# A change to a kernel

A Trainium2 kernel in raw Bass. Each change is traced through the code before it is run; then its result is given, and at the end why.

## The inputs

From the reference program:

~~~python
kernel_name = 'mk_adj_ffn_d2_adj_256_032f1b'
~~~

The reference program's inputs, by name, type and shape:

~~~text
x: float32 [128, 64, 256]
adj: int32 [128, 64, 64]
L0_gnn_W: float32 [256, 256]
L0_gnn_a: float32 [512, 1]
L0_ffn_router_w: float32 [8, 256]
L0_ffn_w1: float32 [8, 256, 256]
L0_ffn_b1: float32 [8, 256]
L0_ffn_w2: float32 [8, 256, 256]
L0_ffn_b2: float32 [8, 256]
L1_gnn_W: float32 [256, 256]
L1_gnn_a: float32 [512, 1]
L1_ffn_Wg: float32 [256, 8]
L1_ffn_bg: float32 [8]
L1_ffn_bias: float32 [8]
L1_ffn_W1: float32 [8, 256, 512]
L1_ffn_b1: float32 [8, 512]
L1_ffn_W2: float32 [8, 512, 256]
L1_ffn_b2: float32 [8, 256]
~~~

## The kernel

This version passes the check below. Parts that the changes do not touch are left out, as marked.

~~~python
import concourse.bass as bass
from concourse import mybir
from contextlib import ExitStack
F32 = mybir.dt.float32
F16 = mybir.dt.float16
BF16 = mybir.dt.bfloat16
I16 = mybir.dt.int16
I32 = mybir.dt.int32
U32 = mybir.dt.uint32
U8 = mybir.dt.uint8
ALU = mybir.AluOpType
ACT = mybir.ActivationFunctionType
# ... lines 13 to 15 left out
NODES = 64
D = 256
KC = D // P
TOKENS = GRAPHS * NODES
TILES = TOKENS // P
WA = D + 2
GT = 8
GROUPS = TILES // GT
# ... lines 24 to 26 left out
ST = SLOT // P
# ... lines 28 to 30 left out
BIG = [TOKENS * TOPK // SLOT // n for n in PHASES]
RUN = [n + MIXED for n in BIG]
KEYS = [n + ST * MIXED for n in BIG]
# ... lines 34 to 54 left out
def at(n):
    return n + AHEAD
def build(nc, x_in, adj, W_gnn, a_gnn, router, gate_b, gate_bias, w1, b1, w2, b2, out):
    ctx = ExitStack()
    with ctx:
        def sb(name, shape, dt=F32):
            return ctx.enter_context(nc.sbuf_tensor(name, shape, dt))
        def sem(name):
            return ctx.enter_context(nc.semaphore(name))
        def sem2(name):
            return [ctx.enter_context(nc.semaphore(f"{name}_{L}")) if single_layer.get(name, L) == L else None for L in range(2)]
# ... lines 66 to 90 left out
        minus_one = sb("minus_one", [P, 1])
        plus_one = sb("plus_one", [P, 1])
# ... lines 93 to 102 left out
        cols = sb("cols", [P, 22 * TILES])
# ... lines 104 to 131 left out
        elu_e = [carve(512) for _ in range(2)]
# ... lines 133 to 141 left out
        y32, yT, y16 = ring0[:, 0:8 * D], ring0[:, 8 * D:12 * D].bitcast(F16), ring0[:, 16 * D:32 * D].bitcast(F16)
# ... lines 143 to 164 left out
        bank = [ctx.enter_context(nc.psum_tensor(f"bank{k}", [P, 512], F32)) for k in range(8)]
        go = sem("go")
        pool_tick = sem("pool_tick")
        const_pool = sem("const_pool")
# ... lines 169 to 188 left out
        tables_ready, mask_ready, pool_diag, pool_rstd, scaled, split_done, yl_ready = by_pool = [sem2(n) for n in (
# ... lines 190 to 192 left out
        (act_diag, exp_done, PT_ev, Wh_ev, elu_exp, xT_ev, y_ready, high_ready, e2_ready, h_act, x_plus_y, yT_act, low_done, squares_done) = by_act = [sem2(n) for n in (
            "act_diag", "exp_done", "PT_ev", "Wh_ev", "elu_exp", "xT_ev", "y_ready",
            "high_ready", "e2_ready", "h_act", "x_plus_y", "yT_act", "low_done", "squares_done")]
        (combined, var_ready, rstd_ready, sm_ready, norm_ready, relu_added, x_done, rs2_ready, hi_ready, yT_ev, gap_ready,
         msum_ready, gates_ready, hot_ready, slots_ready, T_ev, h_high, h_split, o_ev, row_done, mean_ready) = by_dve = [sem2(n) for n in (
            "combined", "var_ready", "rstd_ready", "sm_ready", "norm_ready", "relu_added", "x_done", "rs2_ready", "hi_ready",
# ... lines 199 to 205 left out
        def loop_wait(eng, s, value):
            eng.wait_ge(s, value)
            eng.wait_ge(go, 1)
        def yT_copied(eng, L, i, q):
            if q % 4 == 3:
                loop_wait(eng, yT_act[L], at(i * 2 + q // 4 + 1))
            else:
                loop_wait(eng, yT_ev[L], at(i * 6 + q // 4 * 3 + q % 4 + 1))
        class Chain:
            def __init__(self, eng, s):
                self.eng, self.s, self.n, self.base = eng, s, 0, 0
            def mark(self, ins):
                ins.then_inc(self.s, 1)
                self.n += 1
                return self.n
            def wait(self, n=None):
                loop_wait(self.eng, self.s, self.base + (self.n if n is None else n))
# ... lines 223 to 239 left out
        def xs(t, n=1):
            return cut(X, t * D, n * D)
        def one(name, t, n=1):
            return cut(cols, names.index(name) * TILES + t, n)
        def bc(a, n):
            return a.rearrange("p (m one) -> p m one", one=1).to_broadcast([P, a.shape[1], n])
        def rows(a, n):
            return a.rearrange("p (one m) -> p one m", one=1).to_broadcast([P, n, a.shape[1]])
# ... lines 248 to 255 left out
        def of_slots(eng, table, L, slots, per):
# ... lines 257 to 260 left out
            first = f * KEYS[L] + (BIG[L] + ST * (r - BIG[L]) if mixed[0] else r)
            regs = slot_regs[eng, table.name][:len(slots) + sum(mixed)]
            eng.reg_load(regs, cut(table, first, len(regs)))
            values = iter([eng.snap(r, min_val=0, max_val=(E - 1) * per) for r in regs])
            return [(next(values), next(values)) if m else (next(values),) for m in mixed]
        def phase(s, L, more=0):
            return [(n // RUN[L], n % RUN[L]) for n in range(s, min(s + more, SLOTS[L]))]
        def all_slots(eng, L, table, per, ahead, slot, apart=()):
            def by_number(f, first, last):
                for s in range(f * RUN[L] + first, f * RUN[L] + last, SU):
# ... lines 271 to 273 left out
            for f in range(PHASES[L]):
# ... lines 275 to 277 left out
                with eng.Fori(begin, TURNS[L]) as i:
# ... lines 279 to 291 left out
        def Wh_bank(t):
            return bank[bank_of(t)][:, 0:WA]
        def bank_free(t):
            return max((u + 1 for u in range(t) if bank_of(u) == bank_of(t)), default=0)
        def s_of(g, j):
            return Wh[g % 2].rearrange("p (t c) -> p t c", c=WA)[:, :, D + j:D + j + 1].rearrange("p t one -> p (t one)")
        @block.sync
        def _(sp):
# ... lines 300 to 305 left out
            def load_gnn(L):
                for c in range(KC):
                    sp.dma_start(wg(L, c, 0, D), W_gnn[L][c * P:(c + 1) * P, :]).then_inc(gnn_in[L], 16)
                sp.dma_start(a_rows[:, L * 2 * D:(L + 1) * 2 * D],
                             a_gnn[L].rearrange("f one -> one f").to_broadcast([P, 2 * D])).then_inc(gnn_in[L], 16)
            def load_x(c):
                if c >= 4:
                    sp.wait_ge(x_loaded[c % 4], 16 * (c // 4))
                sp.dma_start(xs(4 * c, 4).rearrange("p (t d) -> p t d", d=D),
# ... lines 315 to 337 left out
            for k, v in enumerate((gate_b, gate_bias)):
                sp.dma_start(gb_bc[:, k * E:(k + 1) * E],
                             v.rearrange("(one e) -> one e", one=1).to_broadcast([P, E])).then_inc(small_in, 16)
            for L in range(2):
                F = HID[L]
# ... lines 343 to 350 left out
                def store_x(g):
                    sp.wait_ge(x_done[1], at(4 * g + 4))
                    sp.dma_start(rows_of()[:, g * GT:(g + 1) * GT, D:2 * D],
                                 xs(g * GT, GT).rearrange("p (t d) -> p t d", d=D)).then_inc(x_stored, 16)
                for g in range(GROUPS):
                    if L == 0:
                        if g + 2 < GROUPS:
# ... lines 358 to 364 left out
                if L == 1:
                    for k in range(2):
                        load_weights(E // 2, k)
                    store_x(GROUPS - 1)
                sp.wait_ge(E_mm[L], at(GROUPS))
                sp.dma_start(b2_bc[:], b2[L].rearrange("(one e) d -> one (e d)", one=1).to_broadcast([P, E * D])).then_inc(b2_in, 16)
                with sp.Fori(0, TILES // 16) as i:
                    for h in range(4):
                        sp.wait_ge(yl_ready[L], at(i * 8 + 2 * h + 2))
                        y4 = y16[:, 4 * h * 512:(4 * h + 4) * 512]
# ... lines 375 to 400 left out
        def _(pool):
            credit(pool, by_pool)
            n = 0
            def step(ins):
                nonlocal n
                n += 1
                ins.then_inc(const_pool, 1)
# ... lines 408 to 414 left out
            for t_, v in ((minus_one, -1.0), (plus_one, 1.0), (plus_two, 2.0), (same_graph, 0.0), (stacked_id, 0.0)):
# ... lines 416 to 421 left out
            def later_constants():
# ... lines 423 to 427 left out
                for t_, pat, base, cm in ((slot_key[0][:, 0:BIG[0]], [[1, BIG[0]]], 0, 0),
# ... lines 429 to 433 left out
                    ins = nc.gpsimd.iota(t_, pattern=pat, base=base, channel_multiplier=cm,
                                         allow_small_or_imprecise_dtypes=True)
                    step(ins)
                pool.sem_inc(const_ready, 1)
            def inverse_root(g):
                v, r, u = (one(n, g * GT, GT) for n in ("var", "rstd", "ta"))
                pool.wait_ge(var_ready[0], at(g + 1))
                for k in range(3):
                    step(nc.gpsimd.tensor_tensor(u, r, r, ALU.mult))
                    step(nc.gpsimd.tensor_tensor(u, u, v, ALU.mult))
                    step(nc.gpsimd.tensor_scalar(u, u, -0.5, 1.5, ALU.mult, ALU.add))
                    ins = nc.gpsimd.tensor_tensor(r, r, u, ALU.mult)
                    if k < 2:
                        step(ins)
                    else:
                        ins.then_inc(pool_rstd[0], 1)
            for L in range(2):
                F = HID[L]
                def cut_weights(e, k):
                    stage, hi, lo = weight_parts(L, e, k)
                    pool.wait_ge(weights_loaded[k][L], e * 16 + 16)
                    pool.sem_inc(pool_tick)
                    nc.gpsimd.tensor_scalar(stage, stage, WSCALE, None, ALU.mult).then_inc(scaled[L], 1)
                    loop_wait(pool, scaled[L], at(e * 4 + 2 * k + 1))
                    nc.gpsimd.tensor_copy(hi, stage).then_inc(scaled[L], 1)
                    loop_wait(pool, scaled[L], at(e * 4 + 2 * k + 2))
                    nc.gpsimd.tensor_tensor(lo, stage, hi, ALU.subtract).then_inc(split_done[L], 1)
                def no_edges(g):
                    pool.wait_ge(adj_loaded[g % 2], 16 * (g // 2) + 16)
                    nc.gpsimd.tensor_scalar(no_edge[:, g * 512:(g + 1) * 512], adj_sb[g % 2], 0, None, ALU.is_le).then_inc(mask_ready[L], 1)
                def diagonal(g):
                    pool.wait_ge(Wh_ev[L], at(GT * g + GT))
                    pool.wait_ge(E_mm[L], at(g))
                    nc.gpsimd.tensor_tensor(diag.rearrange("p (t j) -> p t j", t=GT), rows(stacked_id[:], GT),
                                            bc(s_of(g, 1), NODES), ALU.mult).then_inc(pool_diag[L], 1)
# ... lines 469 to 476 left out
                                in_offset=bass.IndirectOffsetOnAxis(ap=pos_i[k][:, t:t + 1].bitcast(U32), axis=0)
                            ).then_inc(y_gathered[t // 4 % 4], 16)
                def one_hot_rows():
                    for t_, n in ((lanes, P), (blocks, max(STILES))):
                        nc.gpsimd.iota(t_.rearrange("p (l t) -> p l t", t=2), pattern=[[1, n], [0, 2]], base=0, channel_multiplier=0,
                                       allow_small_or_imprecise_dtypes=True).then_inc(tables_ready[L], 1)
                def low_part(e, k):
# ... lines 484 to 489 stand in the diff
                    inverse_root(1)
# ... lines 491 to 504 stand in the diff
                    for g in range(GROUPS):
                        gather_outputs(g)
                        if g == 1:
                            one_hot_rows()
                        if g >= 3:
# ... lines 510 to 522 stand in the diff
                    cut_weights(GROUPS - 1, 0)
                    cut_weights(GROUPS - 1, 1)
                for h in range(4):
                    pool.wait_ge(y_stored[h][L], 16 + 16 * (TILES // 16))
                pool.wait_ge(slots_ready[L], at(1))
                def first_products(L, s):
                    if 3 <= s < RING:
# ... lines 530 to 572 left out
                else:
                    pool.wait_ge(x_stored, 16 * GROUPS)
# ... lines 575 to 596 left out
        def _(pe):
# ... lines 598 to 600 left out
            def column_sums(L):
                pe.wait_ge(gnn_in[L], 48)
                for c in range(KC):
                    last = mm(bank[4][:, 0:D], ones32[:], wg(L, c, 0, D), start=c == 0, stop=c == KC - 1)
                last.then_inc(setup_mm, 1)
            column_sums(0)
            def turn_router():
                pe.wait_ge(routers_in, 32)
                for c in range(KC):
                    last = nc.tensor.transpose(bank[4][:, D + c * E:D + (c + 1) * E], rt_rows[:, c * P:(c + 1) * P], ident[0:E, 0:E])
                last.then_inc(setup_mm, 1)
            def turn_x(L, n, q):
# ... lines 613 to 618 left out
                for a in range(2):
                    for c in range(KC):
                        last = nc.tensor.transpose(bank[q % 2][:, (2 * a + c) * P:(2 * a + c + 1) * P],
                                                   xs(n * GT + 2 * q + a)[:, c * P:(c + 1) * P], ident[:])
                last.then_inc(xT_mm[L], 1)
            def project(L, n, q):
                pe.wait_ge(xT_ev[L], at(4 * n + q + 1))
                for a in range(2):
                    t = GT * n + 2 * q + a
                    if bank_free(t):
                        pe.wait_ge(Wh_ev[L], at(bank_free(t)))
                    for c in range(KC):
                        b = (q % 2) * 512 + (2 * a + c) * P
                        last = mm(Wh_bank(t), xT[:, b:b + P], wg(L, c, 0, WA), start=c == 0, stop=c == KC - 1)
                    last.then_inc(Wh_mm[L], 1)
            def edges(L, n):
                pe.wait_ge((act_diag if L else pool_diag)[L], at(n + 1))
                pe.wait_ge(sm_ready[L], at(n))
                mm(bank[4][:], same_graph[:], diag, start=True, stop=False)
                mm(bank[4][:].rearrange("p (t j) -> p t j", t=GT), ident[:], bc(s1_up if L else s_of(n, 0), NODES),
                   start=False, stop=True).then_inc(E_mm[L], 1)
            def turn_probs(L, g):
                pe.wait_ge(norm_ready[L], at(g + 1))
                pe.wait_ge(PT_ev[L], at(g))
                for t in range(GT):
                    for r in range(2):
                        pr = slice(r * NODES, (r + 1) * NODES)
                        last = mm(bank[5][pr, t * NODES:(t + 1) * NODES], scores[pr, t * NODES:(t + 1) * NODES],
                                  ident[pr, pr], start=True, stop=True)
                last.then_inc(PT_mm[L], 1)
            def attend(L, g, q):
                pe.wait_ge(PT_ev[L], at(g + 1))
                pe.wait_ge(relu_added[L], at(4 * g + q - 1))
                for a in range(2):
                    j = 2 * q + a
                    last = mm(bank[6 + q % 2][:, a * D:(a + 1) * D], probsT[:, j * P:(j + 1) * P],
                              Wh[g % 2][:, j * WA:j * WA + D], start=True, stop=True)
                last.then_inc(H_mm[L], 1)
            for L in range(2):
                F = HID[L]
# ... lines 659 to 678 left out
                def turn_tokens(i, q):
                    pe.wait_ge(yl_ready[L], at(i * 8 + q + 1))
                    yT_copied(pe, L, i, q - 2)
                    for j in range(8):
                        last = nc.tensor.transpose(bank[q % 2][:, j * (P // 2):(j + 1) * (P // 2)].bitcast(F16),
                                                   y16[:, (8 * q + j) * P:(8 * q + j + 1) * P], ident16[:])
                    last.then_inc(yT_mm[L], 1)
                def logits(i, q):
                    p = i * 8 + q - 1
                    yT_copied(pe, L, i, q - 1)
                    for a in range(2):
                        for yh, kc in ((0, 0), (1, 0), (1, 1), (0, 1)):
                            n = E if yh else 2 * E
                            b = ((q - 1) % 2 * 8 + 4 * a + yh * KC + kc) * P
                            last = mm(cut(bank[2 + a], p * 2 * E, n), yT[:, b:b + P],
                                      rt16[:, (L * KC + kc) * 2 * E:(L * KC + kc) * 2 * E + n],
                                      start=(yh, kc) == (0, 0), stop=(yh, kc) == (0, 1))
                    last.then_inc(logit_mm[L], 1)
                for g in range(GROUPS):
                    n = g + 1
                    if n < GROUPS:
# ... lines 700 to 706 left out
                    if n < GROUPS:
                        project(L, n, 2)
                    attend(L, g, 0)
                    if n < GROUPS:
                        project(L, n, 3)
                    attend(L, g, 1)
                    if n == GROUPS:
                        turn_tokens(0, 0)
                    attend(L, g, 2)
                    if n < GROUPS:
# ... lines 717 to 727 left out
                with pe.Fori(1, TILES // 16) as i:
# ... lines 729 to 734 left out
                def low_part(j):
                    stage, hi, _ = weight_parts(1, E // 2 + j // 2, j % 2)
                    pe.wait_ge(high_ready[1], at(E + 1 + j + 1))
                    for h in range(2):
# ... lines 739 to 741 left out
                        mm(bank[(5, 6)[h]][:], ident[:], stage[:, half], start=True, stop=False)
                        mm(bank[(5, 6)[h]][:], minus16[:], hi[:, half], start=False, stop=True).then_inc(low_mm[1], 1)
                def ranks(f, picks):
                    pe.wait_ge(msum_ready[L], at(f + 1))
                    mm(bank[3 * f + 1][:], ones16[:], picks[:, 0:512], start=True, stop=True)
                    mm(bank[3 * f][:], behind16[:], picks[:, 0:512], start=True, stop=True).then_inc(rank_mm[L], 1)
# ... lines 748 to 758 left out
                for g in range(PAIRS // BATCH):
# ... lines 760 to 764 left out
                    for b in range(BATCH):
                        last = mm(bank[2][:, f * nt:f * nt + wide], hot(lane_hot[g % 2], P)[:, b // 2, :, b % 2],
                                  hot(block_hot[g % 2], wide)[:, b // 2, :, b % 2],
                                  start=g % batches == 0 and b == 0, stop=(g + 1) % batches == 0 and b == BATCH - 1)
                    last.then_inc(inv_mm[L], 1)
                def turn_over(s, u, i):
                    v = u % TURN[L]
                    if L == 0:
                        loop_wait(pe, gathered[u % SU], i * (16 * ST) + 16 * ST * (u // SU + 1))
# ... lines 774 to 777 left out
                    else:
                        loop_wait(pe, rows_in[u % RING], i * (16 * ST) + 16 * ST * (u // RING + 1))
                        source = [token_row(ST * (u % RING) + a, 0, D).bitcast(F16) for a in range(ST)]
                    for j in range(4):
                        for a in range(ST):
                            last = nc.tensor.transpose(bank[u % 2][:, (j * ST + a) * (P // 2):(j * ST + a + 1) * (P // 2)].bitcast(F16),
                                                       source[a][:, j * P:(j + 1) * P], ident16[:])
                    last.then_inc(T_mm[L], 1)
                def hidden(s, u, e):
                    loop_wait(pe, T_ev[L], at(s + 1))
                    width = SLOT // len(e)
                    for fc in range(FC):
                        for a, ea in enumerate(e):
                            n = 0
                            h0 = (fc % 2) * SLOT + a * width
                            hb = bank[2 + 2 * (u % 2) + fc // 2][:, h0:h0 + width]
                            for kc in range(KC):
                                for wh, yh in ((0, 0), (0, 1), (1, 0)):
                                    tb = ((u % 2) * 4 + yh * KC + kc) * SLOT + a * width
                                    last = mm(hb, w1_at(L, ea, wh, kc, fc), tT[:, tb:tb + width], start=n == 0, stop=n == 3 * KC - 1)
                                    n += 1
                    last.then_inc(h_mm[L], 1)
                def output(s, u, e):
                    pe.wait_ge(h_split[L], at(s + 1))
                    loop_wait(pe, o_ev[L], at(s - 1))
                    ob = [bank[6 + u % 2][:, a * D:(a + 1) * D] for a in range(ST)]
                    hb = (u % 2) * 4 * SLOT
                    for a in range(ST):
                        for fc in range(FC):
                            for n, (hsrc, wh) in enumerate(((hid_hi, 0), (hid_lo, 0), (hid_hi, 1))):
                                h0 = hb + fc * SLOT + a * P
                                last = mm(ob[a], hsrc[:, h0:h0 + P], w2_at(L, e[a % len(e)], wh, fc), start=fc == 0 and n == 0,
                                          stop=fc == FC - 1 and n == 2)
                    last.then_inc(o_mm[L], 1)
# ... lines 812 to 819 left out
                first = of_slots(pe, slot_block, L, phase(0, L, 2), 8 * F)
                turn_over(0, 0, 0)
                hidden(0, 0, first[0])
                turn_over(1, 1, 0)
                turn_over(2, 2, 0)
                hidden(1, 1, first[1])
                all_slots(pe, L, slot_block, 8 * F, 2, slot, (1,))
        @block.scalar
        def _(act):
            credit(act, by_act)
            A = nc.scalar.activation
            def copy_xT(L, n, q):
                act.wait_ge(xT_mm[L], at(4 * n + q + 1))
                act.wait_ge(Wh_mm[L], at(GT * n + 2 * q - 2))
                A(xT[:, (q % 2) * 512:(q % 2 + 1) * 512], bank[q % 2][:], ACT.Copy).then_inc(xT_ev[L], 1)
            def scale_rows(L, n, j):
                t = GT * n + j
                if j == 0:
                    act.wait_ge((rstd_ready if L else pool_rstd)[L], at(n + 1 + (L == 1 and n > 0)))
                    act.wait_ge(H_mm[L], at(4 * n - 4))
                if L == 1 and t == 4:
# ... lines 841 to 847 stand in the diff
                for j in range(GT):
                    A(diag[:, j * NODES:(j + 1) * NODES], stacked_id[:], ACT.Identity, scale=s_of(n, 1)[:, j:j + 1])
                A(s1_up, s_of(n, 0), ACT.Identity, bias=plus_two[:]).then_inc(act_diag[L], 1)
            def squares(g, h):
                act.wait_ge(mean_ready[1], at(2 * g + h + 1))
                act.wait_ge(squares_done[1], at(2 * g + h))
                for t in range(g * GT + 4 * h, g * GT + 4 * h + 4):
                    ins = A(squared[t % 4], xs(t), ACT.Square, bias=one("tb", t), accum_out=one("var", t))
                ins.then_inc(squares_done[1], 1)
            def exponent(L, g):
                act.wait_ge(sm_ready[L], at(g + 1))
                A(scores, scores, ACT.Exp).then_inc(exp_done[L], 1)
            def copy_probs(L, g):
                act.wait_ge(PT_mm[L], at(g + 1))
                act.wait_ge(H_mm[L], at(4 * g))
                for r in range(2):
                    pr = slice(r * NODES, (r + 1) * NODES)
                    ins = A(probsT.rearrange("p (t c) -> p t c", t=GT)[pr, :, r * NODES:(r + 1) * NODES],
                            bank[5][pr, :].rearrange("p (t j) -> p t j", t=GT), ACT.Copy)
                ins.then_inc(PT_ev[L], 1)
# ... lines 868 to 874 stand in the diff
                A(hi, stage, ACT.Copy, scale=WSCALE)
                A(stage, stage, ACT.Copy, scale=WSCALE).then_inc(high_ready[L], 1)
            for L in range(2):
                F = HID[L]
                FC = F // P
                if L == 1:
                    squares(0, 0)
# ... lines 882 to 891 left out
                if L == 1:
                    diagonal(L, 0)
                    squares(1, 0)
                    squares(1, 1)
                def normalise(i, q):
                    p = i * 4 + q
                    loop_wait(act, yl_ready[L], at(p - 3))
                    for a in range(2):
                        t = 2 * p + a
                        b = (2 * q + a) * D
                        ins = A(y32[:, b:b + D], xs(t), ACT.Identity, scale=one("rs2", t), bias=one("nm2", t))
                    ins.then_inc(y_ready[L], 1)
                for g in range(GROUPS):
                    n = g + 1
                    if n < GROUPS:
# ... lines 907 to 911 left out
                    if n == GROUPS:
                        act.wait_ge(rs2_ready[L], at(1))
# ... lines 914 to 917 left out
                    if n < GROUPS:
# ... lines 919 to 926 left out
                    if n == GROUPS:
                        normalise(0, 2)
                    if n < GROUPS:
# ... lines 930 to 932 left out
                    if n < GROUPS:
# ... lines 934 to 936 left out
                    if n == GROUPS:
                        normalise(0, 3)
                    if n < GROUPS and L == 1:
                        diagonal(L, n)
                    ahead = L == 1 and g + 2 < GROUPS
# ... lines 942 to 947 left out
                def copy_yT(i):
                    p = i * 4 - 1
                    loop_wait(act, yT_mm[L], at(p + 1))
                    loop_wait(act, logit_mm[L], at(p - 1))
                    A(yT[:, 1024:2048], bank[1][:].bitcast(F16), ACT.Copy).then_inc(yT_act[L], 1)
# ... lines 953 to 958 left out
                act.wait_ge(rs2_ready[L], at(2))
                with act.Fori(2, TILES // 8) as i:
                    four_pairs(i)
                copy_yT(TILES // 8)
                def copy_low(j):
                    _, _, lo = weight_parts(1, E // 2 + j // 2, j % 2)
                    for h in range(2):
                        act.wait_ge(low_mm[1], at(2 * j + h + 1))
                        A(lo[:, h * 512:(h + 1) * 512], bank[(5, 6)[h]][:], ACT.Copy, scale=WSCALE).then_inc(low_done[1], 1)
                if L == 1:
                    A(minus16[:], ident16[:], ACT.Copy, scale=-1.0 / WSCALE).then_inc(high_ready[1], 1)
                    act.wait_ge(logit_mm[1], at(TILES // 2))
                    for j in range(E):
# ... lines 972 to 977 left out
                        A(hi, stage, ACT.Copy, scale=WSCALE).then_inc(high_ready[1], 1)
                        if j:
                            copy_low(j - 1)
                    copy_low(E - 1)
                act.wait_ge(gap_ready[L], at(1))
                A(col["ta"], col["tb"], ACT.Exp).then_inc(e2_ready[L], 1)
                if L == 0:
# ... lines 985 to 991 stand in the diff
                    loop_wait(act, h_split[L], at(s - 1))
                    base = L * E * HID[0] // P
                    width = SLOT // len(e)
                    for fc in range(FC):
                        for a, ea in enumerate(e):
                            h0, b0 = ((u % 2) * 4 + fc) * SLOT + a * width, (fc % 2) * SLOT + a * width
                            ins = A(hid[:, h0:h0 + width], bank[2 + 2 * (u % 2) + fc // 2][:, b0:b0 + width],
                                    ACT.Gelu if L == 0 else ACT.Relu, bias=cut(b1T, ea * FC + (base + fc), 1), scale=1.0 / WSCALE)
                    ins.then_inc(h_act[L], 1)
# ... lines 1001 to 1009 left out
                first = of_slots(act, slot_expert, L, phase(0, L, 2), 1)
                for s in range(2):
                    activate(s, s, first[s])
                all_slots(act, L, slot_expert, 1, 2, slot)
        @block.vector
        def _(dve):
            credit(dve, by_dve)
            V = nc.vector
            ch = Chain(dve, own)
            tt, stt, ts = V.tensor_tensor, V.scalar_tensor_tensor, V.tensor_scalar
            stats3 = stats[:].rearrange("p (t s) -> p t s", s=6)
            def st(k):
                return stats3[:, :, k:k + 1].rearrange("p t one -> p (t one)")
            def router_setup():
                dve.wait_ge(routers_in, 32)
                dve.wait_ge(setup_mm, 3)
                ch.mark(V.tensor_copy(rt_sb[:, 0:KC * E], bank[4][:, D:D + KC * E]))
                ch.wait()
                ch.mark(ts(rt_sb[:], rt_sb[:], WSCALE, None, ALU.mult))
# ... lines 1029 to 1033 left out
                tt(rt16_3[:, :, E:2 * E], rt3, rt16_3[:, :, 0:E], ALU.subtract).then_inc(setup_dve, 1)
            def centre_weights(L):
                dve.wait_ge(setup_mm, 1 + 2 * L)
                for c in range(KC):
                    ch.mark(stt(wg(L, c, 0, D), bank[4][:, 0:D], -1.0 / D, wg(L, c, 0, D), ALU.mult, ALU.add))
                ch.wait()
                for c in range(KC):
                    for j in range(2):
                        ch.mark(stt(junk, wg(L, c, 0, D), 1.0, a_rows[:, (2 * L + j) * D:(2 * L + j + 1) * D], ALU.mult, ALU.mult,
# ... lines 1043 to 1047 left out
            def token_scales(L, first, n):
                a, b, c, d, v, r, u, m = (one(k, first, n) for k in ("mean", "tb", "tc", "td", "var", "rs2", "ta", "nm2"))
                sums = [cut(st(k), first, n) for k in (1, 2, 4, 5)]
                ch.wait()
                ch.mark(tt(b, sums[0], sums[2], ALU.subtract))
# ... lines 1053 to 1055 left out
                ch.mark(stt(d, b, 0.25, b, ALU.mult, ALU.mult))
                ch.mark(ts(c, c, 1.0 / D, EPS, ALU.mult, ALU.add))
                ch.wait()
                ch.mark(tt(v, c, d, ALU.add))
                ch.wait()
                ch.mark(ts(r.bitcast(I32), v.bitcast(I32), -0.5, float(ROOT_GUESS), ALU.mult, ALU.add))
                for k in range(3):
                    ch.wait()
                    ch.mark(tt(u, r, r, ALU.mult))
                    ch.wait()
                    ch.mark(stt(u, u, -0.5, v, ALU.mult, ALU.mult))
# ... lines 1067 to 1075 stand in the diff
                t0 = g * GT + 4 * h
                dve.wait_ge(x_plus_y[0], at(TILES // 8))
                dve.wait_ge(y_gathered[t0 // 4 % 4], 128 * (g // 2 + 1))
                for k in range(TOPK):
                    for t in range(t0, t0 + 4):
                        o = (TOPK * (t % (2 * GT)) + k) * D
                        ins = stt(xs(t), ring0[:, o:o + D], one(f"w{k + 1}", t), xs(t), ALU.mult, ALU.add,
                                  **(dict(accum_out=one("mean", t)) if k else {}))
                        if k:
                            ins.then_inc(combined[0], 1)
                    if k == 0:
                        ch.mark(ins)
                        ch.wait()
                dve.wait_ge(combined[0], at(t0 + 4))
                ts(one("tb", t0, 4), one("mean", t0, 4), -1.0 / D, None, ALU.mult).then_inc(mean_ready[1], 1)
# ... lines 1091 to 1095 left out
            def first_norm(L, g):
                ch.wait()
                b, c, d = (one(n, g * GT, GT) for n in ("tb", "tc", "td"))
                ch.mark(tt(b, cut(st(1), g * GT, GT), cut(st(4), g * GT, GT), ALU.subtract))
                ch.mark(tt(c, cut(st(2), g * GT, GT), cut(st(5), g * GT, GT), ALU.add))
                ch.wait()
                ch.mark(stt(d, b, 0.25, b, ALU.mult, ALU.mult))
                ch.wait()
                v, r = (one(n, g * GT, GT) for n in ("var", "rstd"))
                ch.mark(ts(c, c, 1.0 / D, EPS, ALU.mult, ALU.add))
# ... lines 1106 to 1108 left out
                ts(r.bitcast(I32), v.bitcast(I32), -0.5, float(ROOT_GUESS), ALU.mult, ALU.add).then_inc(var_ready[0], 1)
            def first_rstd(first, n):
                v, r_, u = (one(c, first, n) for c in ("var", "rstd", "ta"))
                dve.wait_ge(squares_done[1], at((first + n) // 4))
                ch.mark(ts(v, v, 1.0 / D, EPS, ALU.mult, ALU.add))
                ch.wait()
                ch.mark(ts(r_.bitcast(I32), v.bitcast(I32), -0.5, float(ROOT_GUESS), ALU.mult, ALU.add))
                for k in range(3):
# ... lines 1117 to 1119 left out
                    ch.mark(stt(u, u, -0.5, v, ALU.mult, ALU.mult))
                    ch.wait()
                    ins = stt(r_, u, 1.5, r_, ALU.add, ALU.mult)
                    if k < 2:
                        ch.mark(ins)
                ins.then_inc(rstd_ready[1], 1)
            def soft(L, g):
# ... lines 1127 to 1130 left out
                ch.mark(stt(scores, no_edge[:, g * 512:(g + 1) * 512], NEG_BIG, bank[4][:], ALU.mult, ALU.add))
                ch.wait()
                if L == 1:
                    ch.mark(stt(scores, scores, LEAK, scores, ALU.mult, ALU.max))
# ... lines 1135 to 1138 left out
                tt(s3, s3, bc(row_max, NODES), ALU.subtract).then_inc(sm_ready[L], 1)
            def normalise_probs(L, g):
                s3 = scores.rearrange("p (t j) -> p t j", t=GT)
                dve.wait_ge(exp_done[L], at(g + 1))
                ch.mark(V.tensor_reduce(row_sum, s3, AX.X, ALU.add))
                ch.wait()
                ch.mark(V.reciprocal(rinv, row_sum))
                ch.wait()
                tt(s3, s3, bc(rinv, NODES), ALU.mult).then_inc(norm_ready[L], 1)
# ... lines 1148 to 1154 stand in the diff
                dve.wait_ge(relu_added[L], at(4 * g + q + 1))
                stt(xs(t, 2), elu_e[q % 2], 1.0, xs(t, 2), ALU.min, ALU.add).then_inc(x_done[L], 1)
            def second_stats(L, g):
                dve.wait_ge(x_done[L], at(4 * g + 4))
                for t in range(g * GT, (g + 1) * GT):
                    bn(t)
            for L in range(2):
                F = HID[L]
# ... lines 1163 to 1178 left out
                y16_4 = y16.rearrange("p (t c) -> p t c", c=2 * D)
                y32_4 = y32.rearrange("p (t d) -> p t d", d=D)
                def cut_tokens(i, q, first):
                    p = i * 8 + q
                    v = (q - 2) % 2
                    if not (isinstance(p, int) and p >= TILES // 2):
                        if q % 2 == 0:
                            loop_wait(dve, y_stored[q // 2][L], 16 + i * 16)
                        loop_wait(dve, yT_mm[L], at(p - 7))
                        loop_wait(dve, y_ready[L], at(p + 1))
                        V.tensor_copy(y16_4[:, 2 * q:2 * q + 2, 0:D], y32_4[:, 2 * (q % 4):2 * (q % 4) + 2, :]).then_inc(hi_ready[L], 1)
                    if not (first and q < 2) and (q - 2) % 4 != 3:
                        loop_wait(dve, yT_mm[L], at(p - 1))
                        loop_wait(dve, logit_mm[L], at(p - 3))
                        V.tensor_copy(yT[:, v * 1024:(v + 1) * 1024], bank[v][:].bitcast(F16)).then_inc(yT_ev[L], 1)
                for g in range(GROUPS):
                    ahead = g + 2 < GROUPS
                    soft(L, g)
                    if L == 1 and g + 1 < GROUPS:
# ... lines 1198 to 1205 stand in the diff
                    if g == GROUPS - 1:
                        cut_tokens(0, 0, True)
                        cut_tokens(0, 1, True)
                    if g:
                        second_stats(L, g - 1)
                    if g == GROUPS - 2:
                        token_scales(L, 0, TILES - 2 * GT)
                    if L == 0:
# ... lines 1214 to 1230 stand in the diff
                        add_relu(L, g, 0)
                        if ahead:
                            add_outputs(g + 2, 1)
                        add_relu(L, g, 1)
                        add_exp(L, g, 0)
                        if g == GROUPS - 1:
                            cut_tokens(0, 2, True)
                        add_relu(L, g, 2)
                        add_exp(L, g, 1)
# ... lines 1240 to 1246 stand in the diff
                token_scales(L, TILES - 2 * GT, 2 * GT)
                ch.mark(V.memset(ex[:], 0.0))
                for q in range(5, 8):
                    cut_tokens(0, q, True)
                with dve.Fori(1, TILES // 16) as i:
                    for q in range(8):
                        cut_tokens(i, q, False)
# ... lines 1254 to 1257 left out
                dve.wait_ge(yl_ready[L], at(TILES // 2))
# ... lines 1259 to 1262 left out
                for a in range(2):
                    if L == 0:
                        ch.mark(ts(by_pair(lg2, a), by_pair(bank[2 + a][:], 1), 1.0 / WSCALE, None, ALU.mult))
                    else:
                        ch.mark(stt(by_pair(lg2, a), by_pair(bank[2 + a][:], 1), 1.0 / WSCALE, rows(gb_bc[:, 0:E], TILES // 2), ALU.mult, ALU.add))
                ch.wait()
                for a in range(2):
                    ch.mark(stt(by_pair(lg, a), by_pair(bank[2 + a][:], 0), 1.0 / WSCALE, by_pair(lg2, a), ALU.mult, ALU.add))
# ... lines 1271 to 1274 left out
                for src, mx, M in ((lg, "m1", M1), (lg2, "m2", M2)):
# ... lines 1276 to 1287 left out
                    if M is M1:
                        ch.mark(stt(lg2, M1, -3.0e38, lg, ALU.mult, ALU.add))
                        ch.wait()
                tt(col["tb"], col["m2"], col["m1"], ALU.subtract).then_inc(gap_ready[L], 1)
# ... lines 1292 to 1307 left out
                for f in range(ph):
                    dve.wait_ge(rank_mm[L], at(f + 1))
                    ch.mark(V.tensor_copy(et(big_a[f]), bank[3 * f + 1][:].rearrange("p (t e) -> p e t", e=E)))
# ... lines 1311 to 1314 left out
                for f in range(ph):
                    ch.mark(ts(of(count_i, f).rearrange("p (e one) -> p e one", one=1), et(big_b[f])[:, :, TILES - 1:TILES],
                               float(P - 1), None, ALU.add))
                ch.wait()
                ch.mark(ts(by_f(units_i)[:, :, 0:E], by_f(count_i), SLOT.bit_length() - 1, None, ALU.arith_shift_right))
                ch.mark(ts(by_f(units_i)[:, :, E:2 * E], by_f(count_i), P.bit_length() - 1, 1, ALU.arith_shift_right, ALU.bitwise_and))
# ... lines 1321 to 1325 left out
                ch.mark(tt(units_from, units_to, units, ALU.subtract))
                ch.mark(ts(by_f(smalls_at), by_f(units_to)[:, :, E - 1:E], float(SLOT), float(big * SLOT), ALU.mult, ALU.max))
                ch.mark(ts(by_f(limit), by_f(units_to)[:, :, 0:E], float(SLOT), None, ALU.mult))
                ch.wait()
                ch.mark(ts(by_f(adj_e), by_f(units_from)[:, :, 0:E], float(SLOT), None, ALU.mult))
                ch.mark(stt(by_f(jump), by_f(units_from)[:, :, E:2 * E], float(P), by_f(limit), ALU.mult, ALU.subtract))
# ... lines 1332 to 1334 left out
                for f in range(ph):
                    ch.mark(ts(of(jump, f), of(jump, f), smalls_at[:, f:f + 1], None, ALU.add))
                ch.wait()
                for f in range(ph):
                    ch.mark(tt(et(big_a[f]), et(big_a[f]), bank[3 * f][:].rearrange("p (t e) -> p e t", e=E), ALU.add))
# ... lines 1340 to 1360 left out
                else:
                    ch.mark(V.tensor_copy(pos_i[0], places[:, 0:TILES]))
                    ch.mark(ts(pos_i[1], places[:, TILES:PAIRS], float(RUN[1] * SLOT), None, ALU.add))
                ch.wait()
                ch.mark(ts(tmp_i[0], pos_both[:], P - 1, None, ALU.bitwise_and))
                ch.mark(ts(tmp_i[1], pos_both[:], 7, None, ALU.arith_shift_right))
                if L == 1:
                    ch.mark(ts(place_code[:], places[:, 0:TILES], float(PLACE_CODE), None, ALU.add))
# ... lines 1369 to 1372 left out
                def gate_values(w1, w2):
                    dve.wait_ge(e2_ready[L], at(1))
                    ch.mark(ts(col["tc"], col["ta"], 1.0, None, ALU.add))
# ... lines 1376 to 1381 left out
                for g in range(PAIRS // BATCH):
# ... lines 1383 to 1388 left out
                    def numbers(a, first, n):
                        return a[:, 2 * first:2 * (first + n)].rearrange("p (one l t) -> p one l t", one=1, t=2).to_broadcast([P, BATCH // 2, n, 2])
                    def per_pair(a, n):
                        return a.rearrange("p (c one t) -> p c one t", one=1, t=2).to_broadcast([P, BATCH // 2, n, 2])
# ... lines 1393 to 1412 left out
                row0 = lambda a, n: a[0:1, :].rearrange("p (one e) -> p one e", one=1).to_broadcast([1, n, E])
                key = lambda n: slot_key[L][0:1, 0:n].rearrange("p (s one) -> p s one", one=1).to_broadcast([1, n, E])
# ... lines 1415 to 1418 left out
                for f in range(ph):
                    ch.mark(ts(of(small_to, f)[0:1, :], smalls_at[0:1, f:f + 1].to_broadcast([1, E]), 1.0 / P, float(-ST * big), ALU.mult, ALU.add))
# ... lines 1421 to 1427 left out
                for f in range(ph):
                    ch.mark(tt(cs[f], row0(of(small_to, f), E), key(E), ALU.is_le))
                    ch.mark(stt(late[f], late[f], float(E), late[f], ALU.is_lt, ALU.mult))
# ... lines 1431 to 1433 left out
                codes = bank[2][:, 0:nt * (2 * ph - 1)].bitcast(I32)
                ts(gather_row[:, 0:nt].bitcast(I32), codes[:, 0:nt], 16, TOKENS - 1, ALU.arith_shift_right, ALU.bitwise_and).then_inc(slots_ready[L], 1)
# ... lines 1436 to 1441 left out
                ch.mark(ts(slot_expert[:, 0:ph * keys], to_slot, float(E - 1), None, ALU.min))
                ch.mark(ts(slot_block[:, 0:ph * keys], to_slot, float(E - 1), float(8 * F), ALU.min, ALU.mult))
# ... lines 1444 to 1447 left out
                if L == 1:
                    ts(early_row.bitcast(I32), codes[:, nt:nt + ST * EARLY], 16, TOKENS - 1, ALU.arith_shift_right,
                       ALU.bitwise_and).then_inc(slots_ready[L], 1)
                    ts(gather_row[:, nt:2 * nt].bitcast(I32), codes[:, 2 * nt:3 * nt], 16, PLACE_CODE - 1, ALU.arith_shift_right, ALU.bitwise_and)
                    ts(scatter_row[:, nt:2 * nt].bitcast(I32), codes[:, nt:2 * nt], 16, FIRST_CODE + TOKENS, ALU.arith_shift_right,
                       ALU.bitwise_xor).then_inc(slots_ready[L], 1)
                def copy_T(s, u):
                    loop_wait(dve, T_mm[L], at(s + 1))
                    loop_wait(dve, h_mm[L], at(s - 1))
                    V.tensor_copy(tT[:, (u % 2) * 4 * SLOT:(u % 2 + 1) * 4 * SLOT], bank[u % 2][:].bitcast(F16)).then_inc(T_ev[L], 1)
                def cut_hidden(s, u):
                    loop_wait(dve, h_act[L], at(s + 1))
                    loop_wait(dve, o_mm[L], at(s - 1))
                    hb = (u % 2) * 4 * SLOT
                    V.tensor_copy(hid_hi[:, hb:hb + FC * SLOT], hid[:, hb:hb + FC * SLOT]).then_inc(h_high[L], 1)
                    loop_wait(dve, h_high[L], at(s + 1))
                    tt(hid_lo[:, hb:hb + FC * SLOT], hid[:, hb:hb + FC * SLOT], hid_hi[:, hb:hb + FC * SLOT], ALU.subtract).then_inc(h_split[L], 1)
                def copy_out(s, u, i, e):
                    loop_wait(dve, o_mm[L], at(s + 1))
                    if L == 0:
                        loop_wait(dve, stored[u % SU], i * 16 + 16 * (u // SU + 1))
                    width = ST * D // len(e)
                    for a, ea in enumerate(e):
                        o0 = u % SU * ST * D + a * width
                        ins = stt(o_sb[:, o0:o0 + width].rearrange("p (a d) -> p a d", d=D),
                                  bank[6 + u % 2][:, a * width:(a + 1) * width].rearrange("p (a d) -> p a d", d=D), 1.0 / WSCALE,
                                  rows(cut(b2_bc, ea * D, D), ST // len(e)), ALU.mult, ALU.add)
                    ins.then_inc(o_ev[L], 1)
                def add_to_row(s, u, i, f):
                    j = u % RING
                    loop_wait(dve, o_ev[L], at(s + 1))
                    loop_wait(dve, rows_in[j], i * (16 * ST) + 16 * ST * (u // RING + 1))
                    for a in range(ST):
                        o0 = (u % SU * ST + a) * D
                        k = ST * j + a
                        ins = stt(token_row(k, D, D), o_sb[:, o0:o0 + D], token_row(k, 2 * D + f, 1), token_row(k, D, D), ALU.mult, ALU.add)
                    ins.then_inc(row_done[L], 1)
# ... lines 1485 to 1525 left out
~~~

## The check

Each version is built for the chip and then run in the instruction-level simulator with its race detector on. The run must end, and the outputs must be finite and agree with the reference within bounds. A version can fail by a data race, a semaphore race, a deadlock, NaN or inf, wrong values, a read of memory that it has not written, or a refusal by the build. The simulator fills memory that was never written with NaN and refuses most reads of bytes that still belong to an earlier tile. The race detector takes semaphore waits and drains, with what follows from them, as order. Queue order serves between TensorE's matmuls and transposes, except in the row-tile case below; on another engine it does not order a compute instruction's write after an earlier compute instruction's read, whatever the distance. It also counts as data races, when nothing orders them, two engines on one PSUM bank and 32-partition quadrant, reads included; two matmuls from different row tiles of one tiling mode into one bank and quadrant; and two Pool instructions in which different Q7 cores both read or both write the same 16 partitions, the cores being counted from each operand's start partition. A wait on an engine's compute instruction covers its earlier compute instructions. Most reads of SBUF or PSUM bytes last written under another tensor's name are refused, padding included.

## Change 1, to the kernel above

~~~diff
--- before.py
+++ after.py
@@ -484,6 +484,16 @@
                     stage, hi, lo = weight_parts(L, e, k)
                     pool.wait_ge(high_ready[L], at(e * 2 + k + 1))
                     nc.gpsimd.tensor_tensor(lo, stage, hi, ALU.subtract).then_inc(split_done[L], 1)
+                y16_4 = y16.rearrange("p (t c) -> p t c", c=2 * D)
+                y32_4 = y32.rearrange("p (t d) -> p t d", d=D)
+                def low_tokens(i, q):
+                    loop_wait(pool, hi_ready[L], at(i * 8 + q + 1))
+                    nc.gpsimd.tensor_tensor(y16_4[:, 2 * q:2 * q + 2, D:2 * D], y32_4[:, 2 * (q % 4):2 * (q % 4) + 2, :],
+                                            y16_4[:, 2 * q:2 * q + 2, 0:D], ALU.subtract).then_inc(yl_ready[L], 1)
+                def add_elu(g, q):
+                    t = g * GT + 2 * q
+                    pool.wait_ge(relu_added[0], at(4 * g + q + 1))
+                    nc.gpsimd.tensor_tensor(xs(t, 2), xs(t, 2), elu_e[q % 2], ALU.add).then_inc(x_done[0], 1)
                 if L == 0:
                     inverse_root(0)
                     no_edges(0)
@@ -491,14 +501,29 @@
                     diagonal(0)
                     no_edges(1)
                     later_constants()
-                    for g in range(1, GROUPS):
-                        diagonal(g)
-                        if g + 1 < GROUPS:
-                            inverse_root(g + 1)
-                        if g + 1 < GROUPS:
-                            no_edges(g + 1)
-                        cut_weights(g - 1, 0)
-                        cut_weights(g - 1, 1)
+                    for g in range(GROUPS):
+                        n = g + 1
+                        if g and n < GROUPS:
+                            inverse_root(n)
+                        if g:
+                            add_elu(g - 1, 3)
+                        if g and n < GROUPS:
+                            no_edges(n)
+                        if g:
+                            cut_weights(g - 1, 0)
+                            cut_weights(g - 1, 1)
+                        if n == GROUPS:
+                            low_tokens(0, 0)
+                            low_tokens(0, 1)
+                        add_elu(g, 0)
+                        add_elu(g, 1)
+                        if n < GROUPS:
+                            diagonal(n)
+                        else:
+                            low_tokens(0, 2)
+                        add_elu(g, 2)
+                    add_elu(GROUPS - 1, 3)
+                    low_tokens(0, 3)
                 else:
                     for u in range(SU):
                         pool.wait_ge(stored[u], 16 + 16 * (SLOTS[0] // SU))
@@ -510,13 +535,11 @@
                             low_part((g - 3) // 2, (g - 3) % 2)
                     for g in range(GROUPS - 3, GROUPS):
                         low_part(g // 2, g % 2)
-                y16_4 = y16.rearrange("p (t c) -> p t c", c=2 * D)
-                y32_4 = y32.rearrange("p (t d) -> p t d", d=D)
-                with pool.Fori(0, TILES // 16) as i:
+                for q in range(0 if L else 4, 8):
+                    low_tokens(0, q)
+                with pool.Fori(1, TILES // 16) as i:
                     for q in range(8):
-                        loop_wait(pool, hi_ready[L], at(i * 8 + q + 1))
-                        nc.gpsimd.tensor_tensor(y16_4[:, 2 * q:2 * q + 2, D:2 * D], y32_4[:, 2 * (q % 4):2 * (q % 4) + 2, :],
-                                                y16_4[:, 2 * q:2 * q + 2, 0:D], ALU.subtract).then_inc(yl_ready[L], 1)
+                        low_tokens(i, q)
                 if L == 0:
                     pool.wait_ge(setup_dve, 2)
                     one_hot_rows()
@@ -841,7 +864,7 @@
                     act.wait_ge(rstd_ready[1], at(2))
                 act.wait_ge(Wh_mm[L], at(t + 1))
                 A(Wh[n % 2][:, j * WA:(j + 1) * WA], Wh_bank(t), ACT.Identity,
-                  scale=one("rstd", t), bias=minus_one[:]).then_inc(Wh_ev[L], 1)
+                  scale=one("rstd", t), bias=(minus_one if L else plus_one)[:]).then_inc(Wh_ev[L], 1)
             def diagonal(L, n):
                 act.wait_ge(Wh_ev[L], at(GT * n + GT))
                 act.wait_ge(E_mm[L], at(n))
@@ -868,7 +891,7 @@
             def exp_of_rows(L, g, q):
                 act.wait_ge(H_mm[L], at(4 * g + q + 1))
                 act.wait_ge(x_done[L], at(4 * g + q - 1))
-                A(elu_e[q % 2], bank[6 + q % 2][:], ACT.Exp, bias=plus_one[:]).then_inc(elu_exp[L], 1)
+                A(elu_e[q % 2], bank[6 + q % 2][:], ACT.Exp, bias=(plus_one if L else minus_one)[:]).then_inc(elu_exp[L], 1)
             def high_part(L, e, k):
                 stage, hi, _ = weight_parts(L, e, k)
                 act.wait_ge(weights_loaded[k][L], e * 16 + 16)
@@ -985,7 +1008,7 @@
                     with act.Fori(0, TILES // 8) as i:
                         for v in range(8):
                             t = i * 8 + v
-                            ins = A(xs(t), xs(t), ACT.Identity, scale=one("rstd", t), bias=one("nm2", t))
+                            ins = A(xs(t), xs(t), ACT.Identity, scale=one("rstd", t), bias=one("nmr", t))
                         ins.then_inc(x_plus_y[L], 1)
                 def activate(s, u, e):
                     loop_wait(act, h_mm[L], at(s + 1))
@@ -1067,9 +1090,13 @@
                     ch.wait()
                     ch.mark(stt(r, u, 1.5, r, ALU.add, ALU.mult))
                 ch.wait()
-                if L == 0:
+                last = stt(m, a, -0.5, r, ALU.mult, ALU.mult)
+                if L == 0:
+                    ch.mark(last)
                     ch.mark(ts(one("rstd", first, n), r, 1.0, None, ALU.add))
-                stt(m, a, -0.5, r, ALU.mult, ALU.mult).then_inc(rs2_ready[L], 1)
+                    ch.wait()
+                    last = ts(one("nmr", first, n), m, -1.0, None, ALU.add)
+                last.then_inc(rs2_ready[L], 1)
             def bn(t):
                 ch.mark(V.bn_stats(stats[:, t * 6:(t + 1) * 6], xs(t)))
             def add_outputs(g, h):
@@ -1148,7 +1175,10 @@
             def add_relu(L, g, q):
                 t = g * GT + 2 * q
                 dve.wait_ge(elu_exp[L], at(4 * g + q + 1))
-                stt(xs(t, 2), bank[6 + q % 2][:], -1.0, xs(t, 2), ALU.max, ALU.add).then_inc(relu_added[L], 1)
+                if L == 0:
+                    stt(elu_e[q % 2], elu_e[q % 2], 1.0, bank[6 + q % 2][:], ALU.min, ALU.max).then_inc(relu_added[L], 1)
+                else:
+                    stt(xs(t, 2), bank[6 + q % 2][:], -1.0, xs(t, 2), ALU.max, ALU.add).then_inc(relu_added[L], 1)
             def add_exp(L, g, q):
                 t = g * GT + 2 * q
                 dve.wait_ge(elu_exp[L], at(4 * g + q + 1))
@@ -1198,8 +1228,8 @@
                         first_rstd((g + 1) * GT, GT)
                     if g:
                         add_relu(L, g - 1, 3)
-                    if g:
-                        add_exp(L, g - 1, 2 + (L == 0))
+                    if g and L == 1:
+                        add_exp(L, g - 1, 2)
                     normalise_probs(L, g)
                     if g and L == 1:
                         add_exp(L, g - 1, 3)
@@ -1214,17 +1244,14 @@
                         if ahead:
                             first_stats(L, g + 2, 0)
                         add_relu(L, g, 0)
-                        add_exp(L, g, 0)
                         if ahead:
                             first_stats(L, g + 2, 1)
                         add_relu(L, g, 1)
-                        add_exp(L, g, 1)
                         if ahead:
                             first_norm(L, g + 2)
                         if g == GROUPS - 1:
                             cut_tokens(0, 2, True)
                         add_relu(L, g, 2)
-                        add_exp(L, g, 2)
                     else:
                         if ahead:
                             add_outputs(g + 2, 0)
@@ -1240,7 +1267,7 @@
                 add_relu(L, GROUPS - 1, 3)
                 if L == 1:
                     add_exp(L, GROUPS - 1, 2)
-                add_exp(L, GROUPS - 1, 3)
+                    add_exp(L, GROUPS - 1, 3)
                 cut_tokens(0, 3, True)
                 second_stats(L, GROUPS - 1)
                 cut_tokens(0, 4, True)
~~~

### Trace

**Step 1. The hunks in order.**
- Pool: `low_tokens` (`hi_ready` to `yl_ready`) becomes a function. `add_elu` is new: `relu_added[0]`, `elu_e`, `xs`, `x_done[0]`. The layer-0 Pool loop is rebuilt around it.
- Pool: token block i=0 is peeled, and `Fori` starts at 1.
- ACT: the bias of `Wh` in layer 0 goes from -1 to +1.
- ACT: the bias of the exponent in layer 0 goes from +1 to -1.
- ACT: the `x_plus_y` pass takes bias `nmr` in place of `nm2`.
- DVE: `token_scales` also writes `nmr`.
- DVE: `add_relu` in layer 0 works in place on `elu_e` from bank 6/7.
- DVE: the `add_exp` calls of layer 0 go.

**Step 2. Arithmetic of layer 0.** Softmax rows sum to 1, so `Wh`+1 gives H+1 in bank 6/7. `exp(bank - 1)` is e^H. `stt(elu_e, elu_e, 1.0, bank, ALU.min, ALU.max)` gives max(min(e^H, 1), H+1). For H=2 that is max(1, 3)=3, which is ELU+1. For H=-1 it is max(0.368, 0)=0.368, and ELU+1 is 0.368. Since e^H ≥ H+1, this holds everywhere. x therefore carries +1.

**Step 3. Where does the +1 leave?** `normalise` uses x·rs2 + nm2 with nm2 = -mean·r from the same shifted x, so y is unaffected. The pass `A(xs(t), ..., scale=rstd, bias=nmr)` with `rstd`=r+1 gives (x+1)(r+1) - mean'·r - 1 = x + y. The -1 in `nmr` removes exactly the shift. `store_x` runs only for L=1.

**Step 4. The score columns D and D+1 also get the bias.** The sum s1+s2 moves from -2 to +2 in layer 0. A softmax ignores a constant, but a leaky step would not. The printed step `stt(scores, scores, LEAK, scores, ...)` stands under `if L == 1`, and only layer 1 corrects with `plus_two`; its bias is unchanged. Before the change layer 0 ran 2 too low with no printed correction, which fits a layer 0 with no leak. Lines 1135 to 1138 are left out, so a compensating constant there cannot be excluded. The printed lines show none.

**Step 5. New names and operands.** `one("nmr", ...)` needs the name in a list that is left out; `cols` stays at 22·TILES, and nothing printed contradicts the name. The in-place `stt` has one SBUF and one PSUM tensor input, [P,512] each, fp32. Pool's add has only SBUF operands of 512 columns. Legal. `minus_one` and `plus_one` are both written by Pool before `inverse_root(0)`. The first `Wh` eviction waits for `pool_rstd` at(1), a later Pool instruction, so both constants are covered.

**Step 6. `nmr` order on DVE.** `ch.mark(last)` and `ch.mark(ts(rstd))` are followed by `ch.wait()`, then `nmr` is written and increments `rs2_ready`. ACT has waited for `rs2_ready` at(1) and at(2), covering m, rstd and nmr of both calls. Closed.

**Step 7. `elu_e` with two buffers.** For (g=0, q=0): ACT writes and increments `elu_exp` to at(1), DVE rewrites after that wait, and Pool reads after `relu_added` at(1). ACT's q=2 waits for `x_done` at(1), which is Pool's add 0. For g=3, q=1, `exp_of_rows` waits for at(12), which covers adds 0 to 11, while the previous user of buffer 1 is add 11. For g=7, q=3 it waits for at(30), covering add 29, the previous user. PE reuses bank 6+q%2 after `relu_added` two back; that DVE instruction now does the final read, and ACT's read precedes it through `elu_exp`. Closed.

**Step 8. x rows.** The earlier readers of x in group g are DVE's `first_stats` and PE's `turn_x`. Both precede `relu_added` in the wait chain (`H_mm`, `elu_exp`, DVE's earlier instructions). `second_stats` waits for `x_done` at(4g+4), all four Pool adds. The removed `add_exp` calls took waits on `relu_added`; `add_elu` carries that wait now.

**Step 9. `x_done[0]` has two incrementers: the DVE credit and Pool.** Is that a semaphore race? Pool's first increment follows `relu_added[0]` at(1), which DVE gives only after its credits at the block's start. The body of `credit` is not printed, but it is called first. The increments are ordered.

**Step 10. Deadlock, early trips.** `cut_weights(GROUPS - 1)` with e as expert suggests eight groups. Pool g=0: adds 0 and 1, `diagonal(1)`, add 2. `diagonal(1)` needs `Wh_ev` at(16), thus ACT past at most the exponents of group 0; the last of these, q=3, waits for `x_done` at(2), given before the diagonal. `pool_rstd` at(2) comes from `inverse_root(1)`, ahead of the loop. Pool g=1: `inverse_root(2)` waits for `var_ready` at(3), from DVE's `first_norm(L, 2)` in its trip 0, before `add_relu(0, 2)`. Add (0,3) needs `add_relu(0, 3)`, behind `soft(1)`, which needs the second diagonal and `no_edges(1)`; both are already issued.

**Step 11. Middle trip g=4.** The order is diagonal(4), add (3,2), inverse_root(5), add (3,3), no_edges(5), cut_weights(3), add (4,0). DVE's `second_stats(3)` needs add (3,3), which stands before `cut_weights`. Add (4,0) now stands behind the weights load of expert 3. SP's waits there are left out, but the old code also placed `cut_weights(3)` before diagonal(5), so that load could not depend on diagonal(5).

**Step 12. Last trip g=7.** PE's `turn_tokens(0, 0)` stands before `attend(7, 2)` and waits for `yl_ready` at(1). Pool gives it after add (6,3) and `cut_weights(6)`, from `hi_ready` at(1), where DVE's cut 0 precedes `add_relu(7, 0)`. `low_tokens(0, 2)` waits for cut 2, placed after `add_relu(7, 1)`, which needs normalise(0,2). If ACT first stands at exponent (7,2) or (7,3), it needs adds (7,0) or (7,1), both ahead of `low_tokens(0, 2)`. `low_tokens(0, 3)` follows add (7,3); DVE's cut 3 follows `add_relu(7, 3)`. No cycle.

**Step 13. Token counts.** Layer 0 runs q=0,1,2,3, then 4..7; layer 1 runs 0..7; then i=1..3. `yl_ready` still rises by 8 per i. Buffer reuse in y32 (`normalise` at(p-3)) and y16 (`y_stored`) is unchanged, since Pool follows `hi_ready`.

**Step 14. Weighing.** The riskiest new access is Pool's read of `elu_e` against ACT's rewrite; `act.wait_ge(x_done[L], at(4 * g + q - 1))` closes it. The open points are the unseen score lines and the `nmr` name. The forecast is that the version passes.

Verdict before the run: it passes the check (chance of passing: 82 in 100).

### Result

The version failed with a data race.

~~~text
RaceCondition: Single-core race (core 0)
READ(cols) without proper synchronization with prior op WRITE(cols) which is Pool instruction #61, but this READ is only synchronized with Pool instructions through #57.
Prior Instruction I-687 :  PL TensorTensor wait:S[var_ready_0]>=19 out=[dt.float32@cols_set+336:[[1408, 128], [1, 8]]] in=[dt.float32@cols_set+80:[[1408, 128], [1, 8]], dt.float32@cols_set+80:[[1408, 128], [1, 8]]] op=AluOpType.mult  update:S[const_pool]++1
Current Instruction I-689 :  PL TensorTensor wait:S[const_pool]>=3 out=[dt.float32@cols_set+336:[[1408, 128], [1, 8]]] in=[dt.float32@cols_set+336:[[1408, 128], [1, 8]], dt.float32@cols_set+1232:[[1408, 128], [1, 8]]] op=AluOpType.mult  update:S[const_pool]++1
~~~

## Trying a fix

The message sets two Pool multiplies of `inverse_root` against each other: I-687 writes `u` at `cols_set+336`, and I-689 reads it after waiting only for `const_pool` >= 3. `inverse_root` is nested beside `step`, whose `nonlocal n` counts every Pool step since the constants. The rebuilt loop's `n = g + 1` stands in that same outer scope, so it resets the counter. At g=1 it is 2; the first step of `inverse_root(2)` makes it 3, a count long passed, though the wait line in `step` is left out and only likely uses `n`. The 11 steps also leave `n` at 13, so `no_edges(n)` is skipped and `low_tokens(0, 2)` replaces `diagonal(n)`. A repair must keep the loop's group number out of `n`. Renaming it cures every use; moving `n = g + 1` would not.

~~~diff
--- before.py
+++ after.py
@@ -503,21 +503,21 @@
                     later_constants()
                     for g in range(GROUPS):
-                        n = g + 1
-                        if g and n < GROUPS:
-                            inverse_root(n)
+                        following = g + 1
+                        if g and following < GROUPS:
+                            inverse_root(following)
                         if g:
                             add_elu(g - 1, 3)
-                        if g and n < GROUPS:
-                            no_edges(n)
+                        if g and following < GROUPS:
+                            no_edges(following)
                         if g:
                             cut_weights(g - 1, 0)
                             cut_weights(g - 1, 1)
-                        if n == GROUPS:
+                        if following == GROUPS:
                             low_tokens(0, 0)
                             low_tokens(0, 1)
                         add_elu(g, 0)
                         add_elu(g, 1)
-                        if n < GROUPS:
-                            diagonal(n)
+                        if following < GROUPS:
+                            diagonal(following)
                         else:
                             low_tokens(0, 2)
~~~

With its own name for the next group, the loop leaves the counter of `step` alone, so each multiply of `inverse_root` waits for the one before it, and `no_edges` and `diagonal` run for every group as traced. No semaphore count or buffer is added. The earlier run stopped before most of the new schedule was exercised, so a deadlock around `low_tokens` or a wrong layer-0 score remains possible. The waits on `x_done`, `relu_added` and `elu_exp` appear complete, so passing is likely. Chance of passing: 86 in 100.

The patched version passed the check.

The run confirms that giving the loop its own name removes the race, and that the schedule then ends with right values; the patched version was not run on a chip. The patch cures the fault and gives up no part of the change. The try guessed that the left-out wait in `step` uses `n`, and marked that as likely; the wait for 3 in the message and the pass after a change of name alone bear it out, though the line itself is not printed. No run tested a hunk alone.

## Why change 1 failed

The deciding rule comes from the message: in this check a Pool read after a Pool write needs a wait or a drain that covers that write, and a wait on a count that Pool's earlier waits have already passed orders nothing new. Before the change the loop was `for g in range(1, GROUPS)` and used `g + 1` directly, so only `step` moved the counter.

The same `n` also leaves a deadlock that does not depend on the race: in trip 1 Pool stops at `low_tokens(0, 2)`, so `x_done[0]` stays at at(6), the exponent of group 2 waits for at(7), and DVE never reaches the last trip that would give `hi_ready` at(3). The chip harm of the race itself is unclear, and the version was not run on a chip. Both operands span 128 partitions, so each Q7 core rereads its own partitions. The stale reads that the Trainium skill's GPSIMD Engine Reference describes are of partitions that a different core wrote.

The trace in hindsight. No step visited the assignment `n = g + 1` in the Pool loop. Step 1 called the loop "rebuilt around" `add_elu`, and step 10 placed `inverse_root(2)` only by its wait on `var_ready` at(3). Its internal order through `step` was taken as unchanged. The printed line `nonlocal n` shows that `n` is state of the enclosing Pool function, and the loop is in that function, not in a nested one. Running g=1 by hand, with `n` written down after each call, brings the slip out.

Step 14 called the `elu_e` reuse the riskiest access; its count is right, but the risk lay in `u`. Steps 11, 12 and 13 are false for the failing version, because the same `n` steers the rest of the trip. With eight groups, trips 1 to 6 all skip `no_edges` and take the `else` branch, so step 11 lists a `no_edges(5)` and a `diagonal(4)` that are never emitted. Step 12 finds no cycle, although the early `low_tokens(0, 2)` waits for a cut that DVE makes only in its last trip. Step 13 counts `low_tokens(0, 2)` once. The failing run names only the race. The recount in step 7 holds, and the `nmr` name left open in step 5 stands in the patched version too, which passed.

To carry over. When a change adds a local variable to a Python function that emits instructions, check whether a nested helper reads that name from the outer function or rebinds it through `nonlocal`. A Python counter that sets wait values, overwritten with a smaller value, can turn later waits into waits already met.
